# Attention phase reworked: 64-row Q/K and PV matmul halves, four P buffers with scores three steps ahead, and the output finish spread over several steps

A Trainium2 kernel in raw Bass for eight cores, reviewed for correctness before it was run.

## The reference

~~~python
import numpy as np
import jax
import jax.numpy as jnp
def _softmax(x, axis=-1):
    return jax.nn.softmax(x, axis=axis)
def _gelu(x):
    return jax.nn.gelu(x, approximate=True)
def _silu(x):
    return jax.nn.silu(x)
def _sigmoid(x):
    return jax.nn.sigmoid(x)
def _layernorm(x, axis=-1, eps=1e-5):
    m = jnp.mean(x, axis=axis, keepdims=True)
    v = jnp.var(x, axis=axis, keepdims=True)
    return (x - m) / jnp.sqrt(v + eps)
def _scatter_add(tgt, idx, src, axis=0):
    return tgt.at[idx].add(src)
def _segment_sum(src, seg, n):
    return jax.ops.segment_sum(src, seg, n)
kernel_name = 'mk_seq_preln_d1_jaxref_1024_676e24'
def setup_inputs(seed: int = 0):
    np.random.seed(seed)
    _w = jnp.asarray
    def _L0_attn_setup():
        import jax, jax.numpy as jnp
        import numpy as np
        key = jax.random.key(seed)
        k1, k2, k3 = jax.random.split(key, 3)
        B, S, D, N = (2, 2048, 1024, 16)
        H = D // N
        x = jax.random.normal(k1, (B, S, D), dtype=jnp.float32)
        W_qkv = jax.random.normal(k2, (N, D, 3 * H), dtype=jnp.float32) / np.sqrt(D).astype(np.float32)
        W_out = jax.random.normal(k3, (N, H, D), dtype=jnp.float32) / np.sqrt(D).astype(np.float32)
        return {'x': x, 'W_qkv': W_qkv, 'W_out': W_out}
    _L0_attn_in = _L0_attn_setup()
    def _L0_ffn_setup():
        import jax, jax.numpy as jnp
        import numpy as np
        B, S, D = (4, 2048, 1024)
        N_EXPERTS, EXPERT_SIZE = (16, 256)
        WIDTH = N_EXPERTS * EXPERT_SIZE
        key = jax.random.key(seed)
        k_x, k_w1, k_w2, k_g = jax.random.split(key, 4)
        x = jax.random.normal(k_x, (B, S, D), dtype=jnp.float32)
        w1 = jax.random.normal(k_w1, (D, WIDTH), dtype=jnp.float32) / np.sqrt(D).astype(np.float32)
        b1 = jnp.zeros((WIDTH,), dtype=jnp.float32)
        w2 = jax.random.normal(k_w2, (WIDTH, D), dtype=jnp.float32) / np.sqrt(WIDTH).astype(np.float32)
        b2 = jnp.zeros((D,), dtype=jnp.float32)
        return {'x': x, 'w1': w1, 'b1': b1, 'w2': w2, 'b2': b2}
    _L0_ffn_in = _L0_ffn_setup()
    _d = {
        "L0_attn_x": _L0_attn_in["x"],
        "L0_attn_W_qkv": _L0_attn_in["W_qkv"],
        "L0_attn_W_out": _L0_attn_in["W_out"],
        "L0_ffn_w1": _L0_ffn_in["w1"],
        "L0_ffn_b1": _L0_ffn_in["b1"],
        "L0_ffn_w2": _L0_ffn_in["w2"],
        "L0_ffn_b2": _L0_ffn_in["b2"],
    }
    _x0 = _d["L0_attn_x"]
    _d["L0_attn_x"] = jax.random.normal(jax.random.fold_in(jax.random.key(seed), 1), (8, 2048, 1024), dtype=_x0.dtype)
    del _x0
    return _d
def reference(L0_attn_x, L0_attn_W_qkv, L0_attn_W_out, L0_ffn_w1, L0_ffn_b1, L0_ffn_w2, L0_ffn_b2):
    def _L0_attn_ref(x, W_qkv, W_out):
        import jax, jax.numpy as jnp
        import numpy as np
        B, S, D = x.shape
        head_dim = W_qkv.shape[-1] // 3
        qkv = jnp.einsum('bsd,ndh->bnsh', x, W_qkv)
        q, k, v = jnp.split(qkv, 3, axis=-1)
        scale = jnp.asarray(1.0 / np.sqrt(head_dim), dtype=x.dtype)
        attn = jnp.einsum('bnqh,bnkh->bnqk', q, k) * scale
        mask = jnp.asarray(-10000000000.0, dtype=x.dtype) * (1.0 - jnp.tril(jnp.ones((S, S), dtype=x.dtype)))
        attn = jax.nn.softmax(attn + mask, axis=-1)
        out = jnp.einsum('bnqk,bnkh->bnqh', attn, v)
        out = out.reshape(B, -1, S)
        return jnp.einsum('bds,nhd->bsd', out, W_out)
    def _L0_ffn_ref(x, w1, b1, w2, b2):
        import jax, jax.numpy as jnp
        import numpy as np
        B, S, D = (4, 2048, 1024)
        N_EXPERTS, EXPERT_SIZE = (16, 256)
        WIDTH = N_EXPERTS * EXPERT_SIZE
        h = jax.nn.relu(jnp.einsum('bsd,dw->bsw', x, w1) + b1)
        return jnp.einsum('bsw,wd->bsd', h, w2) + b2
    x = L0_attn_x
    x = x + _L0_attn_ref(_layernorm(x, axis=-1), L0_attn_W_qkv, L0_attn_W_out)
    x = x + _L0_ffn_ref(_layernorm(x, axis=-1), L0_ffn_w1, L0_ffn_b1, L0_ffn_w2, L0_ffn_b2)
    return x
~~~

## The kernel before

This version passed the check below.

~~~python
import numpy as np
from contextlib import ExitStack
import concourse.bass as bass
import concourse.mybir as mybir
from concourse.bass_utils import run_bass_kernel_spmd
F32 = mybir.dt.float32
BF16 = mybir.dt.bfloat16
AF = mybir.ActivationFunctionType
ALU = mybir.AluOpType
AP = bass.AP
S = 2048
D = 1024
NH = 16
HD = 64
NPAIR = NH // 2
TC = 16
DC = 8
W1N = 4096
NWW = 32
TF = 512
NG = S // TF
EPS = 1e-5
MASKBIG = 3e38
STEPS = [(qb, j) for qb in range(4) for j in range(4 * qb + 4)]
NST = len(STEPS)
NSTEP = NPAIR * NST
FILL = [8 if j == 0 else 0 if j == 4 * qb + 3 else 1 for qb, j in STEPS]
def step_cols(n):
    pair, si = divmod(n, NST)
    qb, j = STEPS[si]
    qlo = max(128 * j, 512 * qb)
    return pair, qb, j, qlo, 512 * (qb + 1) - qlo, qlo - 512 * qb
def is_last(n):
    qb, j = STEPS[n % NST]
    return j == 4 * qb + 3
def is_diag(n):
    qb, j = STEPS[n % NST]
    return j >= 4 * qb
def diags(n):
    return 16 * (n // NST) + sum(is_diag(i) for i in range(n % NST))
def build_program():
    nc = bass.Bass("TRN2", target_bir_lowering=False)
    x_d = nc.dram_tensor("x", [S, D], F32, kind="ExternalInput")
    wqk_d = nc.dram_tensor("wqk", [NPAIR, 128, DC * 256], F32, kind="ExternalInput")
    wv_d = nc.dram_tensor("wv", [128, DC * D], F32, kind="ExternalInput")
    wout_d = nc.dram_tensor("wout", [NH, HD, D], F32, kind="ExternalInput")
    w1_d = nc.dram_tensor("w1", [D, W1N], F32, kind="ExternalInput")
    b1_d = nc.dram_tensor("b1", [128, NWW], F32, kind="ExternalInput")
    w2_d = nc.dram_tensor("w2", [W1N, D], F32, kind="ExternalInput")
    b2_d = nc.dram_tensor("b2", [1, D], F32, kind="ExternalInput")
    identf_d = nc.dram_tensor("identf", [128, 128], F32, kind="ExternalInput")
    maskd_d = nc.dram_tensor("maskd", [128, 128], F32, kind="ExternalInput")
    y_d = nc.dram_tensor("y", [S, D], F32, kind="ExternalOutput")
    w1b_d = nc.dram_tensor("w1b", [8, 128, DC * 512], BF16, kind="Internal")
    w2b_d = nc.dram_tensor("w2b", [128, NWW * D], BF16, kind="Internal")
    with ExitStack() as ctx:
        def sb(name, shape, dt):
            return ctx.enter_context(nc.sbuf_tensor(name, shape, dt))
        def sem(name):
            return ctx.enter_context(nc.semaphore(name))
        x_sb = sb("x_sb", [128, TC, D], F32)
        lnf_sb = sb("lnf_sb", [128, DC, S], BF16)
        wstage = sb("wstage", [128, 8, 1024], BF16)
        identb = sb("identb_sb", [128, 128], BF16)
        maskd = sb("maskd_sb", [128, 128], BF16)
        b1c_sb = sb("b1c_sb", [128, NWW], F32)
        ones_sb = sb("ones_sb", [128, 128], BF16)
        WB_sb = sb("WB_sb", [128, D], F32)
        WBp_sb = sb("WBp_sb", [128, NPAIR, HD], F32)
        with nc.sbuf_tensor("lntm_sb", [128, 4, D], BF16) as lntm_sb:
            pass
        osc_sb = sb("osc_sb", [128, 2, 1024], F32)
        bst_sb = sb("bst_sb", [128, 2, 12], F32)
        bag_sb = sb("bag_sb", [128, 16, 2], F32)
        rsd_sb = sb("rsd_sb", [128, 16, 2], F32)
        cst_sb = sb("cst_sb", [128, 1], F32)
        actx = ExitStack()
        def asb(name, shape, dt):
            return actx.enter_context(nc.sbuf_tensor(name, shape, dt))
        v_all = asb("v_all", [128, TC, NPAIR, 192], BF16)
        qpair = asb("qpair", [128, 2, S], BF16)
        kpair = asb("kpair", [128, 2, S], BF16)
        p_sb = asb("p_sb", [128, 3, 1024], BF16)
        rec_sb = asb("rec_sb", [128, 512], F32)
        t_sb = asb("t_sb", [128, TC, 128], BF16)
        actx.close()
        w2hi_sb = sb("w2hi_sb", [128, 16, D], BF16)
        h1_sb = sb("h1_sb", [128, NWW, TF], BF16)
        lnf2_sb = sb("lnf2_sb", [128, 2, DC, TF], BF16)
        arena = ctx.enter_context(nc.psum_tensor([128, 8, 512], F32))
        AR = 8 * 512
        def bankap(b, n=512, row0=0, rows=128):
            return AP(arena, row0 * AR + b * 512, [[AR, rows], [1, n]])
        def w2ap(ww, col):
            if ww < 16:
                return AP(lnf_sb, ww * D + col, [[16 * D, 128], [1, 512]])
            return AP(w2hi_sb, (ww - 16) * D + col, [[16 * D, 128], [1, 512]])
        def slotap(s, dims):
            return AP(wstage, s * 1024, [[8 * 1024, 128]] + dims)
        x_in = [sem(f"x_in{i}") for i in range(4)]
        cst_in, mask_in, b1_in = sem("cst_in"), sem("mask_in"), sem("b1_in")
        wout_in = [sem(f"wout_in{i}") for i in range(4)]
        wv_in = [sem(f"wv_in{i}") for i in range(8)]
        wqk_in = [sem(f"wqk_in{i}") for i in range(4)]
        w1_cast, w2_cast = sem("w1_cast"), sem("w2_cast")
        w1b_in = [sem(f"w1b_in{i}") for i in range(2)]
        w2b_in = [sem(f"w2b_in{i}") for i in range(4)]
        b2_in, y_out = sem("b2_in"), sem("y_out")
        pe_wb, pe_tp, pe_v, pe_qk = sem("pe_wb"), sem("pe_tp"), sem("pe_v"), sem("pe_qk")
        pe_s, pe_pv = sem("pe_s"), sem("pe_pv")
        pe_f1, pe_f2 = sem("pe_f1"), sem("pe_f2")
        act_sd, act_lnf, act_v = sem("act_sd"), sem("act_lnf"), sem("act_v")
        act_p, act_rec = sem("act_p"), sem("act_rec")
        dve_init, dve_wb, dve_st = sem("dve_init"), sem("dve_wb"), sem("dve_st")
        dve_rstd, dve_ln, dve_qk = sem("dve_rstd"), sem("dve_ln"), sem("dve_qk")
        dve_oc, dve_t, dve_mask = sem("dve_oc"), sem("dve_t"), sem("dve_mask")
        dve_h1, dve_y = sem("dve_h1"), sem("dve_y")
        pool_b2, pool_ones = sem("pool_b2"), sem("pool_ones")
        def sync(e):
            for q in range(4):
                if q > 0:
                    e.wait_ge(x_in[q - 1], 16)
                e.dma_start(
                    AP(x_sb, q * 4 * D, [[TC * D, 128], [D, 4], [1, D]]),
                    AP(x_d, q * 4 * 128 * D, [[D, 128], [128 * D, 4], [1, D]]),
                ).then_inc(x_in[q], 16)
            e.dma_start(b1c_sb[:, :], b1_d.ap()).then_inc(b1_in, 16)
            def w1_load(n):
                e.dma_start(
                    slotap(4 * (n % 2), [[1, DC * 512]]),
                    AP(w1b_d, (n % 8) * 128 * DC * 512, [[DC * 512, 128], [1, DC * 512]]),
                ).then_inc(w1b_in[n % 2], 16)
            e.wait_ge(w1_cast, 16 * 8)
            for n in range(2):
                e.wait_ge(pe_qk, 48 + 16 * n)
                w1_load(n)
            e.wait_ge(w2_cast, 16 * 8)
            for i in range(4):
                if i == 2:
                    e.wait_ge(pe_pv, NSTEP)
                buf = lnf_sb if i < 2 else w2hi_sb
                e.dma_start(
                    AP(buf, (i % 2) * 8 * D, [[16 * D, 128], [1, 8 * D]]),
                    AP(w2b_d, i * 8 * D, [[NWW * D, 128], [1, 8 * D]]),
                ).then_inc(w2b_in[i], 16)
            for g in range(NG):
                for n in range(8 * g + 2, min(8 * g + 10, 8 * NG)):
                    e.wait_ge(pe_f1, 4 * (n - 2) + 4)
                    w1_load(n)
                for i in range(8 * g, 8 * g + 8):
                    e.wait_ge(dve_y, i + 1)
                    e.dma_start(
                        AP(y_d, (i // 2) * 128 * D + 512 * (i % 2), [[D, 128], [1, 512]]),
                        x_sb[:, i // 2, 512 * (i % 2):512 * (i % 2) + 512],
                    ).then_inc(y_out, 16)
            e.wait_ge(b1_in, 16)
            for i in range(4):
                e.wait_ge(x_in[i], 16)
                e.wait_ge(w2b_in[i], 16)
            for i in range(2):
                e.wait_ge(w1b_in[i], 16 * 16)
            e.wait_ge(y_out, 16 * 8 * NG)
        def gpsimd(e):
            e.dma_start(identb[:, :], identf_d.ap()).then_inc(cst_in, 16)
            e.dma_start(maskd[:, :], maskd_d.ap()).then_inc(mask_in, 16)
            for k in range(4):
                if k == 0:
                    e.wait_ge(x_in[0], 16)
                e.dma_start(
                    slotap(2 * k, [[1024, 2], [1, 1024]]),
                    AP(wout_d, k * 256 * D, [[D, 128], [128 * D, 2], [1, D]]),
                ).then_inc(wout_in[k], 16)
            for dc in range(DC):
                e.wait_ge(pe_wb, dc // 2 + 1)
                e.dma_start(
                    slotap(dc, [[1, D]]), AP(wv_d, dc * D, [[DC * D, 128], [1, D]])
                ).then_inc(wv_in[dc], 16)
            e.memset(
                AP(v_all, 64, [[TC * NPAIR * 192, 128], [192, TC * NPAIR], [1, 64]]), 1.0
            ).then_inc(pool_ones)
            e.wait_ge(dve_wb, 1)
            e.dma_start(WB_sb[:, :], AP(b2_d, 0, [[0, 128], [1, D]])).then_inc(b2_in, 16)
            for n in range(NPAIR):
                if n == 0:
                    e.wait_ge(pe_v, TC)
                if n >= 4:
                    e.wait_ge(pe_qk, 8 * (n - 4) + 8)
                e.dma_start(
                    slotap(2 * (n % 4), [[1, DC * 256]]),
                    AP(wqk_d, n * 128 * DC * 256, [[DC * 256, 128], [1, DC * 256]]),
                ).then_inc(wqk_in[n % 4], 16)
                if n >= 4:
                    for k in range(2 * n - 8, 2 * n - 6):
                        e.dma_start(
                            AP(w1b_d, k * 128 * DC * 512, [[DC * 512, 128], [512, DC], [1, 512]]),
                            AP(w1_d, 512 * k, [[W1N, 128], [128 * W1N, DC], [1, 512]]),
                        ).then_inc(w1_cast, 16)
                        e.dma_start(
                            AP(w2b_d, 4 * k * D, [[NWW * D, 128], [D, 4], [1, D]]),
                            AP(w2_d, 4 * k * 128 * D, [[D, 128], [128 * D, 4], [1, D]]),
                        ).then_inc(w2_cast, 16)
            e.wait_ge(b2_in, 16)
            for c in range(TC):
                e.wait_ge(dve_ln, TC + c + 1)
                e.tensor_add(x_sb[:, c, :], x_sb[:, c, :], WB_sb[:, :]).then_inc(pool_b2)
            e.wait_ge(cst_in, 16)
            e.wait_ge(mask_in, 16)
            e.wait_ge(w1_cast, 16 * 8)
            e.wait_ge(w2_cast, 16 * 8)
            for i in range(4):
                e.wait_ge(wout_in[i], 16)
            for i in range(8):
                e.wait_ge(wv_in[i], 16)
            for i in range(4):
                e.wait_ge(wqk_in[i], 32)
        def tensor(e):
            def transposes(buf, bank):
                for dc in range(DC):
                    mm = e.matmul(
                        AP(arena, bank * 512 + dc * 128, [[AR, 128], [1, 128]]),
                        lntm_sb[:, buf, dc * 128:(dc + 1) * 128], identb[:, :],
                        start=True, stop=True, skip_group_check=True)
                mm.then_inc(pe_tp)
            def v_chunk(c):
                e.wait_ge(act_lnf, c + 1)
                if c == 1:
                    e.wait_ge(dve_wb, 1)
                if c >= 2:
                    e.wait_ge(act_v, c - 1)
                for h in range(2):
                    for dc in range(DC):
                        if c == 0 and h == 0:
                            e.wait_ge(wv_in[dc], 16)
                        mm = e.matmul(
                            bankap(4 + 2 * (c % 2) + h),
                            lnf_sb[:, dc, c * 128:(c + 1) * 128],
                            wstage[:, dc, h * 512:(h + 1) * 512],
                            start=(dc == 0), stop=(dc == DC - 1),
                            skip_group_check=True)
                mm.then_inc(pe_v)
            def qk(pair, m):
                ch, dc = divmod(m, DC)
                g, isk, done = ch // 2, ch % 2, 8 * pair + ch
                if m == 0:
                    e.wait_ge(wqk_in[pair % 4], 16 * (pair // 4 + 1))
                if dc == 0 and done >= 2:
                    e.wait_ge(dve_qk, done - 1)
                mm = e.matmul(
                    bankap(6 + isk),
                    AP(wstage, (pair % 4) * 2048 + dc * 256 + isk * 128,
                       [[8 * 1024, 128], [1, 128]]),
                    lnf_sb[:, dc, g * 512:(g + 1) * 512],
                    start=(dc == 0), stop=(dc == DC - 1), skip_group_check=True)
                if dc == DC - 1:
                    mm.then_inc(pe_qk)
            def score(n):
                pair, qb, j, qlo, w, off = step_cols(n)
                pr, bank = pair % 2, 2 * (n % 2)
                if j == 0:
                    e.wait_ge(dve_qk, 8 * pair + 2 * qb + 2)
                for h in range(2):
                    mm = e.matmul(
                        AP(arena, (bank + h) * 512 + off, [[AR, 128], [1, w]]),
                        kpair[h * 64:(h + 1) * 64, pr, j * 128:(j + 1) * 128],
                        qpair[h * 64:(h + 1) * 64, pr, qlo:qlo + w],
                        start=True, stop=True, skip_group_check=True)
                mm.then_inc(pe_s)
            def pv(n):
                pair, qb, j, _, w, off = step_cols(n)
                if is_diag(n):
                    e.wait_ge(dve_mask, diags(n + 1))
                for h in range(2):
                    mm = e.matmul(
                        AP(arena, (4 + h) * 512 + off, [[AR, 128], [1, w]]),
                        v_all[:, j, pair, 64 * h:64 * h + 128],
                        AP(p_sb, (n % 3) * 1024 + h * 512, [[3 * 1024, 128], [1, w]]),
                        start=(j == 0), stop=(j == 4 * qb + 3), skip_group_check=True)
                mm.then_inc(pe_pv)
            e.wait_ge(dve_init, 1)
            for kc in range(DC):
                if kc % 2 == 0:
                    e.wait_ge(wout_in[kc // 2], 16)
                for h in range(2):
                    mm = e.matmul(
                        bankap(6 + h), ones_sb[:, 0:128],
                        wstage[:, kc, h * 512:(h + 1) * 512],
                        start=(kc == 0), stop=(kc == DC - 1), skip_group_check=True)
                if kc % 2 == 1:
                    mm.then_inc(pe_wb)
            e.wait_ge(cst_in, 16)
            for c in range(TC):
                e.wait_ge(dve_ln, c + 1)
                if c >= 2:
                    e.wait_ge(act_lnf, c - 1)
                transposes(c % 4, 2 * (c % 2))
                if c >= 2:
                    v_chunk(c - 2)
            v_chunk(TC - 2)
            v_chunk(TC - 1)
            e.wait_ge(act_lnf, TC)
            e.wait_ge(act_v, TC)
            for m in range(64):
                qk(0, m)
            score(0)
            score(1)
            e.wait_ge(pool_ones, 1)
            for n in range(NSTEP):
                pair, qb, j, _, _, _ = step_cols(n)
                m = sum(FILL[:n % NST])
                fill = range(m, m + FILL[n % NST]) if pair + 1 < NPAIR else ()
                e.wait_ge(act_p, n + 1)
                if n + 2 < NSTEP:
                    score(n + 2)
                if j == 0:
                    for m in fill:
                        qk(pair + 1, m)
                    if n > 0:
                        e.wait_ge(dve_oc, 2 * (4 * pair + qb))
                pv(n)
                if j > 0:
                    for m in fill:
                        qk(pair + 1, m)
            e.wait_ge(dve_oc, 8 * NPAIR)
            for t in range(4):
                e.wait_ge(dve_ln, TC + t + 1)
                if t >= 2:
                    e.wait_ge(act_lnf, TC + t - 1)
                transposes(t, 4 + 2 * (t % 2))
            for g in range(NG):
                e.wait_ge(act_lnf, TC + 4 * g + 4)
                for ww in range(NWW):
                    n = NWW * g + ww
                    if ww % 4 == 0:
                        e.wait_ge(w1b_in[(n // 4) % 2], 16 * (n // 8 + 1))
                    if n >= 4:
                        e.wait_ge(dve_h1, n - 3)
                    for dc in range(DC):
                        mm = e.matmul(
                            bankap(ww % 4, TF),
                            AP(wstage, 4 * ((n // 4) % 2) * 1024 + dc * 512 + (ww % 4) * 128,
                               [[8 * 1024, 128], [1, 128]]),
                            lnf2_sb[:, g % 2, dc, :],
                            start=(dc == 0), stop=(dc == DC - 1), skip_group_check=True)
                    mm.then_inc(pe_f1)
                    if g + 1 < NG and ww in (16, 18, 20, 22):
                        t = (ww - 16) // 2
                        e.wait_ge(dve_ln, TC + 4 * (g + 1) + t + 1)
                        if t > 0:
                            e.wait_ge(act_lnf, TC + 4 * (g + 1) + t)
                        transposes(t, 4)
                for i in range(8 * g, 8 * g + 8):
                    c2, dh = (i // 2) % 4, i % 2
                    if i >= 2:
                        e.wait_ge(dve_y, i - 1)
                    for ww in range(NWW):
                        if i == 0 and ww % 8 == 0:
                            e.wait_ge(w2b_in[ww // 8], 16)
                        if i == 8 * g and ww >= 28:
                            e.wait_ge(dve_h1, NWW * g + ww + 1)
                        mm = e.matmul(
                            bankap(6 + dh), h1_sb[:, ww, 128 * c2:128 * c2 + 128],
                            w2ap(ww, 512 * dh),
                            start=(ww == 0), stop=(ww == NWW - 1), skip_group_check=True)
                    mm.then_inc(pe_f2)
        def scalar(e):
            def std(k, i0):
                e.wait_ge(dve_st, 4 * k + 4)
                e.activation(
                    AP(rsd_sb, i0 * 2, [[32, 128], [2, 4]]),
                    AP(bag_sb, i0 * 2 + 1, [[32, 128], [2, 4]]),
                    AF.Sqrt, bias=cst_sb[:, 0:1]).then_inc(act_sd)
            def lnf_evict(idx, dst, bank):
                e.wait_ge(pe_tp, idx + 1)
                e.activation(
                    dst, AP(arena, bank * 512, [[AR, 128], [128, 8], [1, 128]]),
                    AF.Identity).then_inc(act_lnf)
            def v_evict(c):
                e.wait_ge(pe_v, c + 1)
                e.activation(
                    AP(v_all, c * NPAIR * 192,
                       [[TC * NPAIR * 192, 128], [192, NPAIR], [128, 2], [1, HD]]),
                    AP(arena, (4 + 2 * (c % 2)) * 512,
                       [[AR, 128], [128, NPAIR], [64, 2], [1, HD]]),
                    AF.Identity).then_inc(act_v)
            e.wait_ge(dve_init, 2)
            std(0, 0)
            for c in range(TC):
                if c % 4 == 0 and c < 12:
                    std(c // 4 + 1, c + 4)
                lnf_evict(c, lnf_sb[:, :, c * 128:c * 128 + 128], 2 * (c % 2))
                if c >= 2:
                    v_evict(c - 2)
            v_evict(TC - 2)
            v_evict(TC - 1)
            def reciprocal(ep):
                e.wait_ge(dve_oc, 2 * ep + 2)
                if ep >= 1:
                    e.wait_ge(dve_t, ep)
                e.activation(rec_sb[0:64, :], osc_sb[64:128, ep % 2, 0:512], AF.Ln)
                e.activation(rec_sb[64:128, :], osc_sb[0:64, ep % 2, 512:1024], AF.Ln)
                e.drain()
                e.activation(rec_sb[:, :], rec_sb[:, :], AF.Exp, scale=-1.0).then_inc(act_rec)
            ep = 0
            for n in range(NSTEP):
                _, _, _, _, w, off = step_cols(n)
                e.wait_ge(pe_s, n + 1)
                if n >= 3:
                    e.wait_ge(pe_pv, n - 2)
                e.activation(
                    AP(p_sb, (n % 3) * 1024, [[3 * 1024, 128], [512, 2], [1, w]]),
                    AP(arena, 2 * (n % 2) * 512 + off, [[AR, 128], [512, 2], [1, w]]),
                    AF.Exp, scale=0.125).then_inc(act_p)
                if n >= 3 and is_last(n - 3):
                    reciprocal(ep)
                    ep += 1
            reciprocal(ep)
            for g in range(NG):
                std(4 + g, 4 * (g % 2))
                for t in range(4):
                    lnf_evict(
                        TC + 4 * g + t, lnf2_sb[:, g % 2, :, t * 128:t * 128 + 128],
                        4 + 2 * (t % 2) if g == 0 else 4)
        def vector(e):
            def stats(src, idx):
                pb = idx % 2
                e.drain()
                e.bn_stats(bst_sb[:, pb, 0:6], x_sb[:, src, 0:512])
                e.bn_stats(bst_sb[:, pb, 6:12], x_sb[:, src, 512:1024])
                e.drain()
                e.bn_aggr(bag_sb[:, idx, :], bst_sb[:, pb, :]).then_inc(dve_st)
            def rstd(k, i0):
                e.drain()
                e.wait_ge(act_sd, k + 1)
                e.reciprocal(
                    AP(rsd_sb, i0 * 2 + 1, [[32, 128], [2, 4]]),
                    AP(rsd_sb, i0 * 2, [[32, 128], [2, 4]])).then_inc(dve_rstd)
            def normalize(k, src, idx, buf, used):
                if used > 0:
                    e.wait_ge(pe_tp, used)
                e.drain()
                e.wait_ge(dve_rstd, k + 1)
                e.tensor_scalar(
                    lntm_sb[:, buf, :], x_sb[:, src, :],
                    bag_sb[:, idx, 0:1], rsd_sb[:, idx, 1:2],
                    op0=ALU.subtract, op1=ALU.mult).then_inc(dve_ln)
            def qk_evict(pair, ch):
                dst = kpair if ch % 2 else qpair
                g = ch // 2
                e.wait_ge(pe_qk, 8 * pair + ch + 1)
                e.tensor_copy(
                    dst[:, pair % 2, g * 512:(g + 1) * 512], bankap(6 + ch % 2)
                ).then_inc(dve_qk)
            def mask(n):
                e.wait_ge(act_p, n + 1)
                p = AP(p_sb, (n % 3) * 1024, [[3 * 1024, 128], [512, 2], [1, 128]])
                e.tensor_tensor(
                    p, p, AP(maskd, 0, [[128, 128], [0, 2], [1, 128]]), op=ALU.min
                ).then_inc(dve_mask)
            def o_copy(n):
                pair, qb, _, _, _, _ = step_cols(n)
                ep = 4 * pair + qb
                e.wait_ge(pe_pv, n + 1)
                for h in range(2):
                    e.tensor_copy(
                        osc_sb[:, ep % 2, h * 512:(h + 1) * 512], bankap(4 + h)
                    ).then_inc(dve_oc)
            def o_finish(ep):
                pair, qb = divmod(ep, 4)
                e.wait_ge(act_rec, ep + 1)
                e.tensor_mul(
                    AP(rec_sb, 0, [[512, 128], [32, 16], [1, 32]]),
                    AP(rec_sb, 0, [[512, 128], [32, 16], [1, 32]]),
                    AP(WBp_sb, pair * HD + 16 * qb, [[NPAIR * HD, 128], [1, 16], [0, 32]]))
                e.drain()
                for h in range(2):
                    for par in range(2):
                        e.tensor_mul(
                            AP(t_sb, par * 64 * TC * 128 + h * 64 + 16 * qb,
                               [[TC * 128, 64], [128, TC], [1, 16]]),
                            AP(osc_sb, h * 64 * 2048 + (ep % 2) * 1024 + h * 512 + par,
                               [[2048, 64], [2, TC], [32, 16]]),
                            AP(rec_sb, h * 64 * 512 + par, [[512, 64], [2, TC], [32, 16]]))
                e.drain()
                xs = AP(x_sb, 128 * pair + 16 * qb, [[TC * D, 128], [D, TC], [64, 2], [1, 16]])
                e.tensor_add(
                    xs, xs,
                    AP(t_sb, 16 * qb, [[TC * 128, 128], [128, TC], [64, 2], [1, 16]]),
                ).then_inc(dve_t)
            e.memset(ones_sb[:, :], 1.0).then_inc(dve_init)
            e.memset(cst_sb[:, 0:1], EPS).then_inc(dve_init)
            e.wait_ge(pe_wb, 4)
            e.tensor_copy(
                WBp_sb[0:64, :, :], AP(arena, 6 * 512, [[AR, 64], [128, NPAIR], [1, HD]]))
            e.tensor_copy(
                WBp_sb[64:128, :, :],
                AP(arena, 64 * AR + 6 * 512 + 64, [[AR, 64], [128, NPAIR], [1, HD]])
            ).then_inc(dve_wb)
            for q in range(5):
                if q < 4:
                    e.wait_ge(x_in[q], 16)
                    for c in range(4 * q, 4 * q + 4):
                        stats(c, c)
                    rstd(q, 4 * q)
                if q > 0:
                    for c in range(4 * q - 4, 4 * q):
                        normalize(q - 1, c, c, c % 4, c - 3)
            for ch in range(8):
                qk_evict(0, ch)
            ep = 0
            e.wait_ge(mask_in, 16)
            for n in range(NSTEP):
                pair, si = divmod(n, NST)
                if is_diag(n):
                    mask(n)
                if n >= 4 and is_last(n - 4):
                    o_finish(ep)
                    ep += 1
                if pair + 1 < NPAIR:
                    for ch in range(sum(FILL[:si]) // DC, sum(FILL[:si + 1]) // DC):
                        qk_evict(pair + 1, ch)
                if is_last(n):
                    o_copy(n)
            e.drain()
            o_finish(ep)
            for t in range(4):
                stats(t, t)
            rstd(4, 0)
            for t in range(4):
                normalize(4, t, t, t, TC)
            e.wait_ge(b1_in, 16)
            for g in range(NG):
                i0 = 4 * ((g + 1) % 2)
                for ww in range(NWW):
                    e.wait_ge(pe_f1, NWW * g + ww + 1)
                    e.tensor_scalar(
                        h1_sb[:, ww, :], bankap(ww % 4, TF), b1c_sb[:, ww:ww + 1], 0.0,
                        op0=ALU.add, op1=ALU.max).then_inc(dve_h1)
                    if g + 1 < NG:
                        if ww in (1, 3, 5, 7):
                            t = ww // 2
                            stats(4 * (g + 1) + t, i0 + t)
                        if ww == 9:
                            rstd(5 + g, i0)
                        if ww in (11, 12, 13, 14):
                            t = ww - 11
                            normalize(5 + g, 4 * (g + 1) + t, i0 + t, t, TC + 4 * g + 4)
                for i in range(8 * g, 8 * g + 8):
                    c, dh = i // 2, i % 2
                    e.wait_ge(pe_f2, i + 1)
                    if dh == 0:
                        e.wait_ge(pool_b2, c + 1)
                    e.tensor_add(
                        x_sb[:, c, 512 * dh:512 * dh + 512], bankap(6 + dh),
                        x_sb[:, c, 512 * dh:512 * dh + 512]).then_inc(dve_y)
        with nc.Block() as block:
            block.sync(sync)
            block.gpsimd(gpsimd)
            block.tensor(tensor)
            block.vector(vector)
            block.scalar(scalar)
    return nc
def kernel(L0_attn_x, L0_attn_W_qkv, L0_attn_W_out, L0_ffn_w1, L0_ffn_b1,
           L0_ffn_w2, L0_ffn_b2):
    x = np.ascontiguousarray(np.asarray(L0_attn_x, dtype=np.float32))
    wqkv = np.ascontiguousarray(np.asarray(L0_attn_W_qkv, dtype=np.float32))
    wqk = np.ascontiguousarray(
        wqkv[:, :, :128].reshape(NPAIR, 2, DC, 128, 2, HD).transpose(0, 3, 2, 4, 1, 5)
    ).reshape(NPAIR, 128, DC * 256)
    wv = np.ascontiguousarray(
        wqkv[:, :, 128:].reshape(NH, DC, 128, HD).transpose(2, 1, 0, 3)
    ).reshape(128, DC * D)
    wout = np.ascontiguousarray(np.asarray(L0_attn_W_out, dtype=np.float32))
    w1 = np.ascontiguousarray(np.asarray(L0_ffn_w1, dtype=np.float32))
    b1 = np.ascontiguousarray(np.asarray(L0_ffn_b1, dtype=np.float32).reshape(NWW, 128).T)
    w2 = np.ascontiguousarray(np.asarray(L0_ffn_w2, dtype=np.float32))
    b2 = np.ascontiguousarray(np.asarray(L0_ffn_b2, dtype=np.float32)).reshape(1, -1)
    identf = np.eye(128, dtype=np.float32)
    maskd = np.triu(np.full((128, 128), MASKBIG, dtype=np.float32))
    nc = build_program()
    in_maps = []
    for b in range(8):
        in_maps.append({
            "x": np.ascontiguousarray(x[b]),
            "wqk": wqk, "wv": wv, "wout": wout, "w1": w1, "b1": b1,
            "w2": w2, "b2": b2, "identf": identf, "maskd": maskd,
        })
    res = run_bass_kernel_spmd(nc, in_maps, core_ids=list(range(8)))
    out = np.stack([np.asarray(r["y"]) for r in res.results], axis=0)
    return out
~~~

## The change

The change runs the Q/K projections and the PV products as pairs of 64-row matmuls. The two halves of the array work on two PSUM banks at once and then swap, so the whole attention phase uses one row tiling. Scores are issued three steps ahead with four P buffers, and a new FILL table spreads the next pair's projection over the steps. On VectorE the per-block output finish is cut into six parts, one per step, so that it does not delay the masks and Q/K evictions.

~~~diff
--- before.py
+++ after.py
@@ -23,9 +23,15 @@
 MASKBIG = 3e38
 STEPS = [(qb, j) for qb in range(4) for j in range(4 * qb + 4)]
 NST = len(STEPS)
 NSTEP = NPAIR * NST
-FILL = [8 if j == 0 else 0 if j == 4 * qb + 3 else 1 for qb, j in STEPS]
+FILL = (
+    [8, 0, 0, 0]
+    + [6, 1, 1, 0, 0, 1, 1, 1]
+    + [5, 1, 1, 1, 1, 1, 1, 1, 1, 0, 0, 1]
+    + [7, 2, 2, 2, 2, 0, 0, 2, 2, 2, 2, 2, 2, 2, 2, 0]
+)
+NP = 4
 def step_cols(n):
     pair, si = divmod(n, NST)
     qb, j = STEPS[si]
     qlo = max(128 * j, 512 * qb)
@@ -79,9 +85,9 @@
             return actx.enter_context(nc.sbuf_tensor(name, shape, dt))
         v_all = asb("v_all", [128, TC, NPAIR, 192], BF16)
         qpair = asb("qpair", [128, 2, S], BF16)
         kpair = asb("kpair", [128, 2, S], BF16)
-        p_sb = asb("p_sb", [128, 3, 1024], BF16)
+        p_sb = asb("p_sb", [128, NP, 1024], BF16)
         rec_sb = asb("rec_sb", [128, 512], F32)
         t_sb = asb("t_sb", [128, TC, 128], BF16)
         actx.close()
         w2hi_sb = sb("w2hi_sb", [128, 16, D], BF16)
@@ -107,8 +113,9 @@
         w2b_in = [sem(f"w2b_in{i}") for i in range(4)]
         b2_in, y_out = sem("b2_in"), sem("y_out")
         pe_wb, pe_tp, pe_v, pe_qk = sem("pe_wb"), sem("pe_tp"), sem("pe_v"), sem("pe_qk")
         pe_s, pe_pv = sem("pe_s"), sem("pe_pv")
+        pe_qkh, pe_pvh = sem("pe_qkh"), sem("pe_pvh")
         pe_f1, pe_f2 = sem("pe_f1"), sem("pe_f2")
         act_sd, act_lnf, act_v = sem("act_sd"), sem("act_lnf"), sem("act_v")
         act_p, act_rec = sem("act_p"), sem("act_rec")
         dve_init, dve_wb, dve_st = sem("dve_init"), sem("dve_wb"), sem("dve_st")
@@ -131,9 +138,9 @@
                     AP(w1b_d, (n % 8) * 128 * DC * 512, [[DC * 512, 128], [1, DC * 512]]),
                 ).then_inc(w1b_in[n % 2], 16)
             e.wait_ge(w1_cast, 16 * 8)
             for n in range(2):
-                e.wait_ge(pe_qk, 48 + 16 * n)
+                e.wait_ge(pe_qk, 24 + 8 * n)
                 w1_load(n)
             e.wait_ge(w2_cast, 16 * 8)
             for i in range(4):
                 if i == 2:
@@ -183,9 +190,9 @@
             for n in range(NPAIR):
                 if n == 0:
                     e.wait_ge(pe_v, TC)
                 if n >= 4:
-                    e.wait_ge(pe_qk, 8 * (n - 4) + 8)
+                    e.wait_ge(pe_qk, 4 * (n - 4) + 4)
                 e.dma_start(
                     slotap(2 * (n % 4), [[1, DC * 256]]),
                     AP(wqk_d, n * 128 * DC * 256, [[DC * 256, 128], [1, DC * 256]]),
                 ).then_inc(wqk_in[n % 4], 16)
@@ -238,22 +245,26 @@
                             start=(dc == 0), stop=(dc == DC - 1),
                             skip_group_check=True)
                 mm.then_inc(pe_v)
             def qk(pair, m):
-                ch, dc = divmod(m, DC)
-                g, isk, done = ch // 2, ch % 2, 8 * pair + ch
+                g, turn, dc = m // 16, m // 8 % 2, m % 8
                 if m == 0:
                     e.wait_ge(wqk_in[pair % 4], 16 * (pair // 4 + 1))
-                if dc == 0 and done >= 2:
-                    e.wait_ge(dve_qk, done - 1)
-                mm = e.matmul(
-                    bankap(6 + isk),
-                    AP(wstage, (pair % 4) * 2048 + dc * 256 + isk * 128,
-                       [[8 * 1024, 128], [1, 128]]),
-                    lnf_sb[:, dc, g * 512:(g + 1) * 512],
-                    start=(dc == 0), stop=(dc == DC - 1), skip_group_check=True)
+                if dc == 0 and turn == 0 and pair + g > 0:
+                    e.wait_ge(dve_qk, 8 * pair + 2 * g)
+                if dc == 0 and turn == 1:
+                    e.wait_ge(pe_qkh, 4 * pair + g + 1)
+                for isk in range(2):
+                    r = 64 * (isk ^ turn)
+                    mm = e.matmul(
+                        bankap(6 + isk),
+                        AP(wstage, r * 8192 + (pair % 4) * 2048 + dc * 256 + isk * 128,
+                           [[8 * 1024, 64], [1, 128]]),
+                        lnf_sb[r:r + 64, dc, g * 512:(g + 1) * 512],
+                        start=(dc == 0 and turn == 0), stop=(dc == DC - 1 and turn == 1),
+                        skip_group_check=True)
                 if dc == DC - 1:
-                    mm.then_inc(pe_qk)
+                    mm.then_inc(pe_qk if turn else pe_qkh)
             def score(n):
                 pair, qb, j, qlo, w, off = step_cols(n)
                 pr, bank = pair % 2, 2 * (n % 2)
                 if j == 0:
@@ -264,19 +275,26 @@
                         kpair[h * 64:(h + 1) * 64, pr, j * 128:(j + 1) * 128],
                         qpair[h * 64:(h + 1) * 64, pr, qlo:qlo + w],
                         start=True, stop=True, skip_group_check=True)
                 mm.then_inc(pe_s)
-            def pv(n):
+            def pv(n, turn):
                 pair, qb, j, _, w, off = step_cols(n)
-                if is_diag(n):
-                    e.wait_ge(dve_mask, diags(n + 1))
+                if turn == 0:
+                    e.wait_ge(act_p, n + 1)
+                    if is_diag(n):
+                        e.wait_ge(dve_mask, diags(n + 1))
+                else:
+                    e.wait_ge(pe_pvh, n + 1)
                 for h in range(2):
+                    r = 64 * (h ^ turn)
                     mm = e.matmul(
                         AP(arena, (4 + h) * 512 + off, [[AR, 128], [1, w]]),
-                        v_all[:, j, pair, 64 * h:64 * h + 128],
-                        AP(p_sb, (n % 3) * 1024 + h * 512, [[3 * 1024, 128], [1, w]]),
-                        start=(j == 0), stop=(j == 4 * qb + 3), skip_group_check=True)
-                mm.then_inc(pe_pv)
+                        v_all[r:r + 64, j, pair, 64 * h:64 * h + 128],
+                        AP(p_sb, r * NP * 1024 + (n % NP) * 1024 + h * 512,
+                           [[NP * 1024, 64], [1, w]]),
+                        start=(j == 0 and turn == 0), stop=(j == 4 * qb + 3 and turn == 1),
+                        skip_group_check=True)
+                mm.then_inc(pe_pv if turn else pe_pvh)
             e.wait_ge(dve_init, 1)
             for kc in range(DC):
                 if kc % 2 == 0:
                     e.wait_ge(wout_in[kc // 2], 16)
@@ -302,25 +320,30 @@
             for m in range(64):
                 qk(0, m)
             score(0)
             score(1)
+            e.wait_ge(act_p, 1)
+            score(2)
             e.wait_ge(pool_ones, 1)
             for n in range(NSTEP):
                 pair, qb, j, _, _, _ = step_cols(n)
                 m = sum(FILL[:n % NST])
-                fill = range(m, m + FILL[n % NST]) if pair + 1 < NPAIR else ()
-                e.wait_ge(act_p, n + 1)
-                if n + 2 < NSTEP:
-                    score(n + 2)
+                fill = list(range(m, m + FILL[n % NST])) if pair + 1 < NPAIR else []
+                if j > 0:
+                    pv(n, 0)
+                if n + 3 < NSTEP:
+                    e.wait_ge(act_p, n + 2)
+                    score(n + 3)
                 if j == 0:
-                    for m in fill:
+                    for m in fill[:-1]:
                         qk(pair + 1, m)
+                    fill = fill[-1:]
                     if n > 0:
                         e.wait_ge(dve_oc, 2 * (4 * pair + qb))
-                pv(n)
-                if j > 0:
-                    for m in fill:
-                        qk(pair + 1, m)
+                    pv(n, 0)
+                for m in fill:
+                    qk(pair + 1, m)
+                pv(n, 1)
             e.wait_ge(dve_oc, 8 * NPAIR)
             for t in range(4):
                 e.wait_ge(dve_ln, TC + t + 1)
                 if t >= 2:
@@ -403,15 +426,15 @@
             ep = 0
             for n in range(NSTEP):
                 _, _, _, _, w, off = step_cols(n)
                 e.wait_ge(pe_s, n + 1)
-                if n >= 3:
-                    e.wait_ge(pe_pv, n - 2)
+                if n >= NP:
+                    e.wait_ge(pe_pv, n - NP + 1)
                 e.activation(
-                    AP(p_sb, (n % 3) * 1024, [[3 * 1024, 128], [512, 2], [1, w]]),
+                    AP(p_sb, (n % NP) * 1024, [[NP * 1024, 128], [512, 2], [1, w]]),
                     AP(arena, 2 * (n % 2) * 512 + off, [[AR, 128], [512, 2], [1, w]]),
                     AF.Exp, scale=0.125).then_inc(act_p)
-                if n >= 3 and is_last(n - 3):
+                if n >= 4 and is_last(n - 4):
                     reciprocal(ep)
                     ep += 1
             reciprocal(ep)
             for g in range(NG):
@@ -442,18 +465,17 @@
                 e.tensor_scalar(
                     lntm_sb[:, buf, :], x_sb[:, src, :],
                     bag_sb[:, idx, 0:1], rsd_sb[:, idx, 1:2],
                     op0=ALU.subtract, op1=ALU.mult).then_inc(dve_ln)
-            def qk_evict(pair, ch):
-                dst = kpair if ch % 2 else qpair
-                g = ch // 2
-                e.wait_ge(pe_qk, 8 * pair + ch + 1)
-                e.tensor_copy(
-                    dst[:, pair % 2, g * 512:(g + 1) * 512], bankap(6 + ch % 2)
-                ).then_inc(dve_qk)
+            def qk_evict(pair, g):
+                e.wait_ge(pe_qk, 4 * pair + g + 1)
+                for isk, dst in enumerate((qpair, kpair)):
+                    e.tensor_copy(
+                        dst[:, pair % 2, g * 512:(g + 1) * 512], bankap(6 + isk)
+                    ).then_inc(dve_qk)
             def mask(n):
                 e.wait_ge(act_p, n + 1)
-                p = AP(p_sb, (n % 3) * 1024, [[3 * 1024, 128], [512, 2], [1, 128]])
+                p = AP(p_sb, (n % NP) * 1024, [[NP * 1024, 128], [512, 2], [1, 128]])
                 e.tensor_tensor(
                     p, p, AP(maskd, 0, [[128, 128], [0, 2], [1, 128]]), op=ALU.min
                 ).then_inc(dve_mask)
             def o_copy(n):
@@ -463,30 +485,34 @@
                 for h in range(2):
                     e.tensor_copy(
                         osc_sb[:, ep % 2, h * 512:(h + 1) * 512], bankap(4 + h)
                     ).then_inc(dve_oc)
-            def o_finish(ep):
+            def o_finish(ep, part):
                 pair, qb = divmod(ep, 4)
-                e.wait_ge(act_rec, ep + 1)
-                e.tensor_mul(
-                    AP(rec_sb, 0, [[512, 128], [32, 16], [1, 32]]),
-                    AP(rec_sb, 0, [[512, 128], [32, 16], [1, 32]]),
-                    AP(WBp_sb, pair * HD + 16 * qb, [[NPAIR * HD, 128], [1, 16], [0, 32]]))
-                e.drain()
-                for h in range(2):
-                    for par in range(2):
-                        e.tensor_mul(
-                            AP(t_sb, par * 64 * TC * 128 + h * 64 + 16 * qb,
-                               [[TC * 128, 64], [128, TC], [1, 16]]),
-                            AP(osc_sb, h * 64 * 2048 + (ep % 2) * 1024 + h * 512 + par,
-                               [[2048, 64], [2, TC], [32, 16]]),
-                            AP(rec_sb, h * 64 * 512 + par, [[512, 64], [2, TC], [32, 16]]))
-                e.drain()
-                xs = AP(x_sb, 128 * pair + 16 * qb, [[TC * D, 128], [D, TC], [64, 2], [1, 16]])
-                e.tensor_add(
-                    xs, xs,
-                    AP(t_sb, 16 * qb, [[TC * 128, 128], [128, TC], [64, 2], [1, 16]]),
-                ).then_inc(dve_t)
+                if part == 0:
+                    e.wait_ge(act_rec, ep + 1)
+                    e.tensor_mul(
+                        AP(rec_sb, 0, [[512, 128], [32, 16], [1, 32]]),
+                        AP(rec_sb, 0, [[512, 128], [32, 16], [1, 32]]),
+                        AP(WBp_sb, pair * HD + 16 * qb, [[NPAIR * HD, 128], [1, 16], [0, 32]]))
+                elif part < 5:
+                    h, par = divmod(part - 1, 2)
+                    if part == 1:
+                        e.drain()
+                    e.tensor_mul(
+                        AP(t_sb, par * 64 * TC * 128 + h * 64 + 16 * qb,
+                           [[TC * 128, 64], [128, TC], [1, 16]]),
+                        AP(osc_sb, h * 64 * 2048 + (ep % 2) * 1024 + h * 512 + par,
+                           [[2048, 64], [2, TC], [32, 16]]),
+                        AP(rec_sb, h * 64 * 512 + par, [[512, 64], [2, TC], [32, 16]]))
+                else:
+                    e.drain()
+                    xs = AP(x_sb, 128 * pair + 16 * qb,
+                            [[TC * D, 128], [D, TC], [64, 2], [1, 16]])
+                    e.tensor_add(
+                        xs, xs,
+                        AP(t_sb, 16 * qb, [[TC * 128, 128], [128, TC], [64, 2], [1, 16]]),
+                    ).then_inc(dve_t)
             e.memset(ones_sb[:, :], 1.0).then_inc(dve_init)
             e.memset(cst_sb[:, 0:1], EPS).then_inc(dve_init)
             e.wait_ge(pe_wb, 4)
             e.tensor_copy(
@@ -503,26 +529,25 @@
                     rstd(q, 4 * q)
                 if q > 0:
                     for c in range(4 * q - 4, 4 * q):
                         normalize(q - 1, c, c, c % 4, c - 3)
-            for ch in range(8):
-                qk_evict(0, ch)
-            ep = 0
+            for g in range(4):
+                qk_evict(0, g)
             e.wait_ge(mask_in, 16)
-            for n in range(NSTEP):
-                pair, si = divmod(n, NST)
-                if is_diag(n):
-                    mask(n)
-                if n >= 4 and is_last(n - 4):
-                    o_finish(ep)
-                    ep += 1
-                if pair + 1 < NPAIR:
-                    for ch in range(sum(FILL[:si]) // DC, sum(FILL[:si + 1]) // DC):
-                        qk_evict(pair + 1, ch)
-                if is_last(n):
+            for n in range(NSTEP + 10):
+                if n < NSTEP:
+                    pair, si = divmod(n, NST)
+                    if is_diag(n):
+                        mask(n)
+                    if pair + 1 < NPAIR:
+                        for g in range(sum(FILL[:si]) // 16, sum(FILL[:si + 1]) // 16):
+                            qk_evict(pair + 1, g)
+                for part in range(5, -1, -1):
+                    last = n - 5 - part
+                    if 0 <= last < NSTEP and is_last(last):
+                        o_finish(4 * (last // NST) + STEPS[last % NST][0], part)
+                if n < NSTEP and is_last(n):
                     o_copy(n)
-            e.drain()
-            o_finish(ep)
             for t in range(4):
                 stats(t, t)
             rstd(4, 0)
             for t in range(4):
~~~

## The check

The check is the build for the chip, then a run in the instruction-level simulator with its race detector on. The run must end, and the outputs must be finite and agree with the reference within bounds. The ways it can end:

A. it passes
B. a data race: two accesses to the same memory (SBUF, PSUM or DRAM) that nothing orders, a PSUM bank conflict among them
C. a semaphore race: a wait that different increments can meet, or an increment or clear that is not ordered with a wait and can change what the wait sees
D. deadlock or hang: instructions wait on each other for ever, whether the build finds the cycle, the simulator stops, or the run times out
E. NaN or inf turns up in an output or on the way
F. wrong values: finite, but they differ from the reference by more than the check allows
G. a read of memory that was never written or still holds another tile's data, or an access out of bounds
H. the build refuses the kernel: no space, an operand or instruction that the hardware rules do not allow, or a check of the builder such as low-precision accumulation
I. the chip stops the program with an error

## The review, before the run

**FILL and Q/K counts.** The four rows of FILL sum to 8, 11, 14 and 31, which is 64 over 40 entries. Groups of 16 complete at si 6, 20, 28 and 38, and `qk_evict` uses the same sums. `pe_qk` now rises 4 per pair. The waits `24 + 8 * n` and `4 * (n - 4) + 4` match the wstage slots they protect. `dve_qk` still rises 8 per pair, and `8 * pair + 2 * g` is the right count before reusing banks 6 and 7. Safe.

**Q/K halves.** `r * 8192` is partition r of wstage. Both halves of the contraction reach each bank, and only turn 0, dc 0 starts the group. The swap of row tiles is ordered by `e.wait_ge(pe_qkh, 4 * pair + g + 1)`. Safe.

**Scores.** `score(n + 3)` reuses the banks of step n+1 and follows `e.wait_ge(act_p, n + 2)`. Safe.

**P buffers.** `exp(n)` waits for `pe_pv` at n-3, which is the end of `pv(n - 4, 1)`, the last reader of that slot. Turn 0 takes the `act_p` and mask waits for both turns. Safe.

**Space.** The attention tensors grow to 78 KiB per partition. The FFN tensors laid over them take 80 KiB, so the peak does not move.

**PV row tiles.** Turn 0 to turn 1 is ordered by `pe_pvh`. For j > 0, `pv(n, 1)` is followed directly by `pv(n + 1, 0)`. That writes bank 4 from rows 0–63 after rows 64–127 wrote it, with no PE completion wait between. The Trainium skill (PSUM) says different row tiles must not write one bank at the same time. Here the intervening matmul on rows 0–63, together with in-order starts, probably keeps them apart, but no semaphore says so. This is a doubt for the race detector.

**Output finish.** This place deserves the least trust. In the DVE loop, `last = n - 5 - part`, so part p of a block that ends at step L runs at n = L + 5 + p. Part 0 runs at L+5 and part 5 at L+10. Blocks end at si 3, 11, 23 and 39, and then at 43, which is si 3 of the next pair. The gap from 39 to 43 is only four steps, while the finish spans six.

- ep 3 (L = 39): part 0 at n = 44, part 4 at n = 48, part 5 at n = 49.
- ep 4 (L = 43): part 0 at n = 48.

At n = 48, VectorE runs part 4 of ep 3 and then part 0 of ep 4. The latter begins with `e.wait_ge(act_rec, ep + 1)`, that is `act_rec >= 5`. The fifth increment comes from `reciprocal(4)` on ScalarE, which first does `e.wait_ge(dve_t, ep)`, that is `dve_t >= 4`. `dve_t` is incremented only by part 5. Its increments come at n = 13, 21 and 33 for ep 0 to 2, and at n = 49 for ep 3.

The fourth increment therefore lies behind the VectorE wait that needs it. VectorE waits for ScalarE and ScalarE waits for VectorE. TensorE then runs out of `act_p` increments.

Running `range(5, -1, -1)` puts older parts first within one step, but part 5 of ep 3 belongs to the next step. The `dve_t` wait cannot simply be dropped, because it protects the single `rec_sb` that parts 1 to 4 of the previous block read.

The old code ran the whole finish at L + 4. ep 3 was done at n = 43, before ep 4 was due at n = 47, so no cycle existed.

The other gaps are 8, 12 and 16 steps, so pair 0 gets through. For ep 1, part 0 is at n = 16, and ep 0 ended at n = 13.

**Other finish hazards.** Drains precede parts 1 and 5. The two `osc_sb` buffers are not rewritten before their readers have run. The tail `NSTEP + 10` reaches part 5 of the last block at n = 329. Numerics are the same sums in another order.

Chances: A 2%, B 18%, C 1%, D 75%, E 1%, F 1%, G 1%, H 1%, I 0%.

Forecast: D

## The result

The version failed with a data race.

~~~text
PsumBankConflict: PSUM bank conflict (core 0): PE WRITE(arena_43) and the earlier PE WRITE(arena_43) both use PSUM bank 4, partitions 0-31, and nothing orders them: the earlier instruction is PE instruction #555 and engine PE is only synchronized with PE instructions through #552. PSUM collision: two Tensor Engine matmuls from different row tiles (stationary operands at SBUF partitions 64 and 0, tiling mode 64x128) write the same PSUM bank quadrant (partitions 0-127 and 0-127) without ordering. The PE array runs different row tiles of one tiling mode concurrently; on trn2 this is NRT error 1004 (PSUM_COLLISION) at 4 or more fp32 columns per matmul and silently wrong sums at 1-2 columns. Order the two with a semaphore wait, or put them on different banks. (neuron-cc's scheduler fences such pairs, in a pass concourse does not run; Tile serializes the accesses to each PSUM bank.)
Prior Instruction I-962 :  PE Matmult out=[dt.float32@arena_43_set+2048:[[4096, 128], [1, 512]]] in=[dt.bfloat16@p_sb_set+262144:[[4096, 64], [1, 512]], dt.bfloat16@v_all_set+1572864:[[24576, 64], [1, 128]]] start_tensor_calc=False stop_tensor_calc=False tile_size=(64, 128) tile_position=(64, 0) 
Current Instruction I-966 :  PE Matmult out=[dt.float32@arena_43_set+2176:[[4096, 128], [1, 384]]] in=[dt.bfloat16@p_sb_set+1024:[[4096, 64], [1, 384]], dt.bfloat16@v_all_set+1536:[[24576, 64], [1, 128]]] start_tensor_calc=False stop_tensor_calc=False tile_size=(64, 128) tile_position=(0, 0) 
~~~

## The repair

A later version passed the same check. Against the failing version:

~~~diff
--- before.py
+++ after.py
@@ -87,7 +87,7 @@
         qpair = asb("qpair", [128, 2, S], BF16)
         kpair = asb("kpair", [128, 2, S], BF16)
         p_sb = asb("p_sb", [128, NP, 1024], BF16)
-        rec_sb = asb("rec_sb", [128, 512], F32)
+        rec_sb = asb("rec_sb", [128, 2, 512], F32)
         t_sb = asb("t_sb", [128, TC, 128], BF16)
         actx.close()
         w2hi_sb = sb("w2hi_sb", [128, 16, D], BF16)
@@ -276,9 +276,10 @@
                         qpair[h * 64:(h + 1) * 64, pr, qlo:qlo + w],
                         start=True, stop=True, skip_group_check=True)
                 mm.then_inc(pe_s)
-            def pv(n, turn):
+            def pv(n, k):
                 pair, qb, j, _, w, off = step_cols(n)
-                if turn == 0:
+                turn = k ^ (n & 1)
+                if k == 0:
                     e.wait_ge(act_p, n + 1)
                     if is_diag(n):
                         e.wait_ge(dve_mask, diags(n + 1))
@@ -291,9 +292,9 @@
                         v_all[r:r + 64, j, pair, 64 * h:64 * h + 128],
                         AP(p_sb, r * NP * 1024 + (n % NP) * 1024 + h * 512,
                            [[NP * 1024, 64], [1, w]]),
-                        start=(j == 0 and turn == 0), stop=(j == 4 * qb + 3 and turn == 1),
+                        start=(j == 0 and k == 0), stop=(j == 4 * qb + 3 and k == 1),
                         skip_group_check=True)
-                mm.then_inc(pe_pv if turn else pe_pvh)
+                mm.then_inc(pe_pv if k else pe_pvh)
             e.wait_ge(dve_init, 1)
             for kc in range(DC):
                 if kc % 2 == 0:
@@ -417,12 +418,13 @@
             v_evict(TC - 1)
             def reciprocal(ep):
                 e.wait_ge(dve_oc, 2 * ep + 2)
-                if ep >= 1:
-                    e.wait_ge(dve_t, ep)
-                e.activation(rec_sb[0:64, :], osc_sb[64:128, ep % 2, 0:512], AF.Ln)
-                e.activation(rec_sb[64:128, :], osc_sb[0:64, ep % 2, 512:1024], AF.Ln)
+                if ep >= 2:
+                    e.wait_ge(dve_t, ep - 1)
+                rec = rec_sb[:, ep % 2, :]
+                e.activation(rec_sb[0:64, ep % 2, :], osc_sb[64:128, ep % 2, 0:512], AF.Ln)
+                e.activation(rec_sb[64:128, ep % 2, :], osc_sb[0:64, ep % 2, 512:1024], AF.Ln)
                 e.drain()
-                e.activation(rec_sb[:, :], rec_sb[:, :], AF.Exp, scale=-1.0).then_inc(act_rec)
+                e.activation(rec, rec, AF.Exp, scale=-1.0).then_inc(act_rec)
             ep = 0
             for n in range(NSTEP):
                 _, _, _, _, w, off = step_cols(n)
@@ -488,11 +490,12 @@
                     ).then_inc(dve_oc)
             def o_finish(ep, part):
                 pair, qb = divmod(ep, 4)
+                rb = 512 * (ep % 2)
                 if part == 0:
                     e.wait_ge(act_rec, ep + 1)
                     e.tensor_mul(
-                        AP(rec_sb, 0, [[512, 128], [32, 16], [1, 32]]),
-                        AP(rec_sb, 0, [[512, 128], [32, 16], [1, 32]]),
+                        AP(rec_sb, rb, [[1024, 128], [32, 16], [1, 32]]),
+                        AP(rec_sb, rb, [[1024, 128], [32, 16], [1, 32]]),
                         AP(WBp_sb, pair * HD + 16 * qb, [[NPAIR * HD, 128], [1, 16], [0, 32]]))
                 elif part < 5:
                     h, par = divmod(part - 1, 2)
@@ -503,7 +506,7 @@
                            [[TC * 128, 64], [128, TC], [1, 16]]),
                         AP(osc_sb, h * 64 * 2048 + (ep % 2) * 1024 + h * 512 + par,
                            [[2048, 64], [2, TC], [32, 16]]),
-                        AP(rec_sb, h * 64 * 512 + par, [[512, 64], [2, TC], [32, 16]]))
+                        AP(rec_sb, h * 64 * 1024 + rb + par, [[1024, 64], [2, TC], [32, 16]]))
                 else:
                     e.drain()
                     xs = AP(x_sb, 128 * pair + 16 * qb,
~~~

## Which parts matter

Each of these was run through the same check:

- only the part of the repair at lines 90 to 90 (from `rec_sb = asb("rec_sb", [128, 512], F32)`) of the failing version: was refused by the build ("AssertionError: TensorTensor input 1 (rec_sb) accesses 64 partitions starting at partition 32; an SBUF/PSUM operand of a non-DMA instruction must start at partition 0 (up to 128 partitions), 64 (up to 64) or 32 or 96 (up to 32) /   line 604, in kernel: nc = build_program() /   line 584, in build_program: block.vector(vector)")
- only the part of the repair at lines 279 to 281 (from `def pv(n, turn):`) of the failing version: deadlocked ("DeadlockException: Deadlock detected! / simulate(): machine quiescent with 5 timeline(s) still parked — deadlock: /   core 0 I-241: parked on SemWait { wait: SyncWait { sync_type: semaphore, id: 136, ant_name: Some("pe_qk"), wait_mode: sem_ge_imm, wait_value: Some(8), wait_reg: None }, receive_overhead_ns: 8 }")
- only the part of the repair at lines 420 to 425 (from `if ep >= 1:`) of the failing version: was refused by the build ("IndexError: too many indices for AP: access pattern is 2-dimensional, but 3 were indexed /   line 605, in kernel: nc = build_program() /   line 586, in build_program: block.scalar(scalar)")
- the repair without its part at lines 90 to 90 (from `rec_sb = asb("rec_sb", [128, 512], F32)`) of the failing version: was refused by the build ("AssertionError: TensorTensor input 1 (rec_sb) accesses 64 partitions starting at partition 128; an SBUF/PSUM operand of a non-DMA instruction must start at partition 0 (up to 128 partitions), 64 (up to 64) or 32 or 96 (up to 32) /   line 607, in kernel: nc = build_program() /   line 587, in build_program: block.vector(vector)")
- the repair without its part at lines 294 to 296 (from `start=(j == 0 and turn == 0), stop=(j == 4 * qb + 3 and turn == 1),`) of the failing version: deadlocked ("DeadlockException: Deadlock detected! / simulate(): machine quiescent with 5 timeline(s) still parked — deadlock: /   core 0 I-241: parked on SemWait { wait: SyncWait { sync_type: semaphore, id: 136, ant_name: Some("pe_qk"), wait_mode: sem_ge_imm, wait_value: Some(8), wait_reg: None }, receive_overhead_ns: 8 }")
- the repair without its part at lines 420 to 425 (from `if ep >= 1:`) of the failing version: was refused by the build ("AssertionError: activation free size mismatch: AP[0] has 1024 elements per partition, AP[1] has 512 elements per partition /   line 606, in kernel: nc = build_program() /   line 587, in build_program: block.scalar(scalar)")

## Why

The fault is that consecutive PV steps write one PSUM bank from different row tiles without ordering.

**The pair in the message.** In `pv(n, turn)` the row is `r = 64 * (h ^ turn)` and the bank is `4 + h`. Bank 4 (h = 0) is therefore written from row 0 in turn 0 and from row 64 in turn 1.

- The prior matmul has p_sb offset 262144 = 64·4096, so r = 64 and slot 0. Its v_all offset 1572864 = 64·24576 gives j = 0, pair 0.
- The current matmul has p_sb offset 1024 (slot 1, r = 0) and v_all offset 1536 (j = 1). Arena column 2176 is bank 4 plus 128, with width 384, so qb = 0.
- These are `pv(0, 1)` and `pv(1, 0)`, both with h = 0.

**What orders them.** The `pe_pvh` wait sits before turn 1 and orders it after turn 0 of the same step; it does not order the next step's turn 0 after this turn 1. For j > 0, the next step's turn 0 waits on `act_p` and perhaps `dve_mask`, which track ScalarE and VectorE and do not depend on `pv(0, 1)`. This fits "#555" against "only synchronized … through #552": after `pv(0, 0)` come two Q/K matmuls, then `pv(0, 1)`. Bank 5 has the mirrored pattern. At j = 0 with n > 0 the `dve_oc` wait closes the gap.

**What removes it.** `turn = k ^ (n & 1)` reverses the half order on odd steps. `pv(0, 1)` and `pv(1, 0)` now both use row 64 for bank 4, and the row tile changes only inside a step, behind `pe_pvh`. By the code this removes the race, because no unordered pair from different row tiles remains in banks 4 and 5.

The increments must follow k. For n = 1 with the old `mm.then_inc(pe_pv if turn else pe_pvh)`, the first half has turn 1 and raises `pe_pv`. The second half then waits for `pe_pvh >= 2`, and the only increment that could supply it comes from matmuls placed after that wait. TensorE waits on itself. Both runs with the new turn but without lines 294 to 296 deadlocked, with `pe_qk` stuck below 8, that is, inside pair 0.

`stop` follows k as well, so that it still marks the last matmul issued, since blocks end on odd steps (3, 11, 23, 39); no run shows what the old `stop` would do. `start` is unchanged in effect, since blocks begin on even steps.

**Lines unrelated to the message.** The `rec_sb` lines and the `dve_t` wait have nothing to do with the reported race. By the code they remove a second fault:

- ScalarE runs `reciprocal(4)` in trip 47, after exp(47) and before exp(48). It waits for `dve_t >= 4`.
- VectorE gives the fourth `dve_t` in trip 49 (ep 3, part 5). Earlier in its order, in trip 48, `mask(48)` waits for `act_p >= 49`, which is exp(48).
- Each waits for the other.

Two `rec_sb` slots and `e.wait_ge(dve_t, ep - 1)` relax the wait to 3, which arrives in trip 33.

The two `rec_sb` parts that were run singly and left out singly (line 90 and lines 420 to 425) were refused by the build over partitions, indices or sizes. Those runs show only that these edits belong together.

**Not settled.** No run has the complete PV part without the `rec_sb` part, so the second deadlock is traced but not run. The two deadlocks shown are not it: by trip 48 `pe_qk` would already have passed 8.

## On a chip

The Trainium skill (PSUM) says two TensorE writes from different row tiles into one bank and quadrant at the same time raise error 1004 at four or more fp32 columns, and these writes have 384 to 512. Whether this sequence would really overlap is not shown, since a matmul on rows 0–63 into bank 5 lies between the two and matmuls start and complete in program order. The traced second fault, by the code alone, would also hang a chip.

## The review in hindsight

The review found the exact pair: "`pv(n, 1)` is followed directly by `pv(n + 1, 0)`", with bank 4 written from rows 64–127 and then rows 0–63. It then discounted it: "the intervening matmul on rows 0–63, together with in-order starts, probably keeps them apart". That is a timing argument. The check includes a race detector, and the review itself noted that "no semaphore says so". Listing the waits of `pv(1, 0)`, namely `act_p` and `dve_mask`, shows that neither depends on `pv(0, 1)`.

It also did not set the two faults in time. The PV pair first occurs between steps 0 and 1, and the deadlock it forecast forms only in trips 47 and 48. Even with the deadlock certain, the earlier fault decides which failure comes first. B got 18%.

The deadlock cycle through `dve_t` is supported by the code and by what the repair changes, though no run isolates it. One detail is off: VectorE does not reach "part 4 of ep 3 and then part 0 of ep 4" in trip 48. Step 48 is diagonal (qb 1, j 4), so `mask(48)` blocks first on `act_p >= 49`, behind the same `reciprocal(4)`.

## What to carry to other kernels

When matmuls are split into row tiles that swap banks, list for each bank the sequence of row tiles across step boundaries as well as inside a step, and require a completion wait or an explicit drain at every change between row tiles of one tiling mode. Letting the next step begin with the row tile the last one ended on removes the change, but the semaphore increments must then follow issue order and not the tile index. When two suspicions stand, work out the trip at which each first bites, since in a check that stops at the first fault the earlier one decides the result.
